# A change to a kernel

A Trainium2 kernel in raw Bass. Each change is traced through the code before it is run; then its result is given, and at the end why.

## The inputs

From the reference program:

~~~python
kernel_name = 'mk_seq_preln_d1_jaxref_r2_fc97ed'
_drawn_inputs = setup_inputs
def setup_inputs(seed: int=0):
    np.random.seed(seed)
    _w = jnp.asarray
    def _L0_attn_setup():
        import jax, jax.numpy as jnp
        import numpy as np
        EPS = 1e-08
        def unit_projection(x):
            f = jnp.fft.fft(x)
            f = f / (jnp.abs(f) + EPS)
            return jnp.fft.ifft(f).real
        def bind(a, b):
            return jnp.fft.ifft(jnp.fft.fft(a) * jnp.fft.fft(b)).real
        def unbind(s, a):
            return jnp.fft.ifft(jnp.fft.fft(s) * jnp.conj(jnp.fft.fft(a))).real
        key = jax.random.key(seed)
        B, S, D = (4, 2048, 512)
        ks = jax.random.split(key, 7)
        scale = 1.0 / np.sqrt(D)
        x = jax.random.normal(ks[0], (B, S, D), dtype=jnp.float32)
        Wq = jax.random.uniform(ks[1], (D, D), jnp.float32, -scale, scale)
        bq = jax.random.uniform(ks[2], (D,), jnp.float32, -scale, scale)
        Wk = jax.random.uniform(ks[3], (D, D), jnp.float32, -scale, scale)
        bk = jax.random.uniform(ks[4], (D,), jnp.float32, -scale, scale)
        Wv = jax.random.uniform(ks[5], (D, D), jnp.float32, -scale, scale)
        bv = jax.random.uniform(ks[6], (D,), jnp.float32, -scale, scale)
        return {'x': x, 'Wq': Wq, 'bq': bq, 'Wk': Wk, 'bk': bk, 'Wv': Wv, 'bv': bv}
    _L0_attn_in = _L0_attn_setup()
    def _L0_ffn_setup():
        import jax, jax.numpy as jnp
        import numpy as np
        DIM = 512
        DEPTH = 7
        PAR = 8
        N_NODES = 2 ** (DEPTH + 1) - 1
        WIDTH = PAR * N_NODES
        key = jax.random.key(seed)
        k1, k2, k3, k4 = jax.random.split(key, 4)
        init_k = float(np.sqrt(1.0 / DIM))
        init_k2 = float(np.sqrt(1.0 / ((DEPTH + 1) * PAR)))
        oldx = jax.random.normal(k1, (4, 1024, DIM), dtype=jnp.float32)
        W_in = jax.random.uniform(k2, (WIDTH, DIM), jnp.float32, -init_k, init_k)
        b_in = jax.random.uniform(k3, (WIDTH,), jnp.float32, -init_k, init_k)
        W_out = jax.random.uniform(k4, (DIM, WIDTH), jnp.float32, -init_k2, init_k2)
        return {'oldx': oldx, 'W_in': W_in, 'b_in': b_in, 'W_out': W_out}
    _L0_ffn_in = _L0_ffn_setup()
    _d = {'L0_attn_x': _L0_attn_in['x'], 'L0_attn_Wq': _L0_attn_in['Wq'], 'L0_attn_bq': _L0_attn_in['bq'], 'L0_attn_Wk': _L0_attn_in['Wk'], 'L0_attn_bk': _L0_attn_in['bk'], 'L0_attn_Wv': _L0_attn_in['Wv'], 'L0_attn_bv': _L0_attn_in['bv'], 'L0_ffn_W_in': _L0_ffn_in['W_in'], 'L0_ffn_b_in': _L0_ffn_in['b_in'], 'L0_ffn_W_out': _L0_ffn_in['W_out']}
    _x0 = _d['L0_attn_x']
    _d['L0_attn_x'] = jax.random.normal(jax.random.fold_in(jax.random.key(seed), 1), (2, 4096, 512), dtype=_x0.dtype)
    del _x0
    return _d
def setup_inputs(seed=0):
    import zlib
    import numpy as np
    out = dict(_drawn_inputs(seed))
    spreads = {}
    factors = {'L0_ffn_b_in': 5.354}
    for name, (base, spread) in spreads.items():
        noise = np.random.default_rng([zlib.crc32(name.encode()), seed]).standard_normal(out[name].shape)
        drawn = base * np.exp(spread * noise) if base else spread * noise
        out[name] = jnp.asarray(drawn.astype(out[name].dtype))
    for name, factor in factors.items():
        out[name] = (out[name] * factor).astype(out[name].dtype)
    return out
~~~

## The kernel

This version passes the check below. Parts that the changes do not touch are left out, as marked.

~~~python
from contextlib import ExitStack
import concourse.bass as bass
from concourse import mybir
P = 128
D = 512
KT = D // P
SEQ = 4096
TOK = 8192
T = 256
J = T // P
NB = TOK // T
SEQ_BLOCKS = SEQ // T
TREES = 8
NODES = 255
INNER = 127
WIDTH = TREES * 2 * P
HB = D // 2
NCOS = HB + 1
MIRRORED = list(range(NCOS)) + list(range(D - 1, NCOS - 1, -1))
ALU = mybir.AluOpType
ACT = mybir.ActivationFunctionType
F32 = mybir.dt.float32
F16 = mybir.dt.float16
I32 = mybir.dt.int32
AX_X = mybir.AxisListType.X
RMAX = bass.bass_isa.ReduceOp.max
X_SCALE = 2.0 ** 11
LN_EPS = 1e-5
UNIT_EPS = 1e-8
ONE_EXP = 1 << 23
TOP = 14
A_DOWN = 2.0 ** -10
TABLE_SCALE = 2.0 ** 14
IDFT_SCALE = 2.0 / D / TABLE_SCALE
Q, K, V, G_IN, G_OUT = range(5)
GROUPS = 5
SCALE_ORDER = (Q, G_IN, K, G_OUT, V)
TURN_Q, TURN_K, TURN_V, TURN_IN, TURN_OUT = (SCALE_ORDER.index(g) + 1 for g in (Q, K, V, G_IN, G_OUT))
PIECES = 4
PEEK_KEPT = 34
ARENA = 24064
class Pieces:
    count = 0
def build(nc, x, wq, wk, wv, b_qkv, w_in_t, b_in_t, w_out_t, dft, table_hi, table_lo, table_sp, ln_eps_d, ident_d, path_d,
          flags, keep_d, out):
    with ExitStack() as ctx:
        def sb(name, shape, dt=F32):
            return ctx.enter_context(nc.sbuf_tensor(name, shape, dt))
        def sem(name):
            return ctx.enter_context(nc.semaphore(name))
        wf_hi = sb("wf_hi", [P, 3, KT, D], F16)
        wf_lo = sb("wf_lo", [P, 3, KT, D], F16)
        win_mem = sb("win_mem", [P, KT * WIDTH])
        wout_mem = sb("wout_mem", [P, 2 * TREES * D])
        half = KT * WIDTH // 2
        win_hi = win_mem[:, 0:half].bitcast(F16).rearrange("p (k w) -> p k w", k=KT)
        win_lo = win_mem[:, half:].bitcast(F16).rearrange("p (k w) -> p k w", k=KT)
        wout_hi = wout_mem[:, 0:half].bitcast(F16).rearrange("p (m d) -> p m d", d=D)
# ... lines 59 to 64 left out
        flag = sb("flag", [P, 2])
        keep = sb("keep", [P, NB + 1])
        bias_f = sb("bias_f", [P, KT, 3])
        bias_im0 = sb("bias_im0", [P, 3])
        bias_in = sb("bias_in", [P, 2, TREES])
        thr = sb("thr", [P, TREES])
        eps_s = sb("eps_s", [P, 3])
        eps_sp = sb("eps_sp", [96, 1])
        ln_eps = sb("ln_eps", [P, 1])
        s_logit = sb("s_logit", [P, 1])
        s_act = sb("s_act", [P, 1])
        s_out = sb("s_out", [P, 1])
# ... lines 77 to 79 left out
        sc = sb("sc", [P, GROUPS])
        inv = sb("inv", [P, GROUPS])
        arena = sb("arena", [P, ARENA])
        spot = [0]
        def take(words):
            spot[0] += words
            return arena[:, spot[0] - words:spot[0]]
# ... lines 87 to 97 left out
        xr = take(J * D).rearrange("p (j d) -> p j d", j=J)
# ... lines 99 to 128 left out
        dft_s = ffn_mem[:, 0:2048].rearrange("p (k f) -> p k f", k=KT)
        wnat_s = ffn_mem[:, 2048:8192].rearrange("p (x k d) -> p x k d", x=3, k=KT)
        wout_s = ffn_mem
        peek_s = arena[:, 0:2 * TREES * D // 2]
        wf_s = arena[:, 4096:4096 + 3 * KT * D].rearrange("p (x k f) -> p x k f", x=3, k=KT)
        win_s = wout_mem[:, :]
        b_nat = sb("b_nat", [P, KT, 3])
        fb_s = sb("fb_s", [P, KT, 3])
        bank_a = [ctx.enter_context(nc.psum_tensor(f"bank_a{n}", [P, D], F32)) for n in range(3)]
        bank_b = [ctx.enter_context(nc.psum_tensor(f"bank_b{n}", [P, D], F32)) for n in range(2)]
        bank_c = [ctx.enter_context(nc.psum_tensor(f"bank_c{n}", [P, D], F32)) for n in range(3)]
        const_in = sem("const_in")
# ... lines 141 to 143 left out
        win_in = sem("win_in")
        peek_in = sem("peek_in")
        peek_abs = sem("peek_abs")
        wout_in = sem("wout_in")
        cleared = sem("cleared")
        fw_full = sem("fw_full")
        fw_copied = sem("fw_copied")
        fb_full = sem("fb_full")
        fb_copied = sem("fb_copied")
        scanned = sem("scanned")
        peak_kept = sem("peak_kept")
        grp_max = sem("grp_max")
        grp_all = sem("grp_all")
        grp_step = sem("grp_step")
        scaled = sem("scaled")
        consts_done = sem("consts_done")
        wf_hi_done = sem("wf_hi_done")
        wf_lo_done = sem("wf_lo_done")
# ... lines 162 to 224 left out
        def steps(eng, step):
            step(-1, False, True, True)
            step(0, True, True, True)
            with eng.Fori(1, NB - 2) as i:
                step(i, True, True, True)
            step(NB - 2, True, True, False)
            step(NB - 1, True, False, False)
        def chunks(flat):
            w = flat.shape[1] // PIECES
            return [flat[:, c * w:(c + 1) * w] for c in range(PIECES)]
        N_CONST = 7
        block = ctx.enter_context(nc.Block())
        @block.sync
        def _(sp):
            sp.dma_start(dft_s, dft.rearrange("(k p) f -> p k f", p=P)).then_inc(dft_in, 16)
            sp.dma_start(b_nat[:, :, :], b_qkv).then_inc(dft_in, 16)
            sp.dma_start(wnat_s[:, Q], wq.rearrange("(k p) d -> p k d", p=P)).then_inc(proj_in[Q], 16)
            sp.dma_start(ident[:, :], ident_d).then_inc(ident_in, 16)
            sp.dma_start(xa, x_v[0]).then_inc(x_loaded, 16)
            sp.dma_start(wnat_s[:, K], wk.rearrange("(k p) d -> p k d", p=P)).then_inc(proj_in[K], 16)
            sp.dma_start(wnat_s[:, V], wv.rearrange("(k p) d -> p k d", p=P)).then_inc(proj_in[V], 16)
            sp.dma_start(win_s.rearrange("p (k w) -> p k w", k=KT),
                         w_in_t.rearrange("(k p) w -> p k w", p=P)).then_inc(win_in, 16)
            sp.dma_start(bias_in[:, :, :], b_in_t.rearrange("p (c t) -> p c t", c=2)).then_inc(win_in, 16)
            sp.dma_start(path[:, :], path_d).then_inc(const_in, 16)
            sp.dma_start(flag[:, :], flags).then_inc(const_in, 16)
            sp.dma_start(keep[:, :], keep_d).then_inc(const_in, 16)
            sp.dma_start(tab_hi[:, :, :], table_hi.rearrange("(k p) n -> p k n", p=P)).then_inc(const_in, 16)
            sp.dma_start(tab_lo[:, :, :], table_lo.rearrange("(k p) n -> p k n", p=P)).then_inc(const_in, 16)
            sp.dma_start(tab_sp[:, :], table_sp).then_inc(const_in, 16)
            sp.dma_start(ln_eps[:, :], ln_eps_d).then_inc(const_in, 16)
            w_out_v = w_out_t.rearrange("(m p) d -> p m d", p=P)
            for h in range(2):
                if h:
                    sp.wait_ge(peak_kept, PEEK_KEPT)
                sp.dma_start(peek_s.rearrange("p (m d) -> p m d", d=D),
                             w_out_v[:, h * TREES:(h + 1) * TREES, :]).then_inc(peek_in, 16)
            sp.wait_ge(fw_full, 3 * KT)
            sp.wait_ge(fb_full, 1)
            sp.dma_start(wout_s.rearrange("p (m d) -> p m d", d=D), w_out_v).then_inc(wout_in, 16)
            def held(value):
                return value if isinstance(value, int) else sp.snap(sp.to_reg(value))
            def step(i, ffn, attn, nxt):
                n = i + 1
                normalised, copied, loaded = held(J * (n + 1)), held(16 * (n + 1)), held(16 * (n + 1))
                residual, first, second = held(J * i + J), held(J * i + 1), held(J * i + 2)
                if attn:
                    sp.wait_ge(consts_done, 1)
                    if ffn:
                        sp.wait_ge(x1_ready, residual)
                    sp.wait_ge(x_loaded, loaded)
                    sp.dma_start(xr, xa).then_inc(xr_ready, 16)
                if nxt:
                    sp.wait_ge(consts_done, 1)
                    sp.wait_ge(ln1_done, normalised)
                    sp.wait_ge(xr_ready, copied)
                    sp.dma_start(xa, x_v[n + 1]).then_inc(x_loaded, 16)
                if ffn:
                    for j, have in enumerate((first, second)):
                        sp.wait_ge(consts_done, 1)
                        sp.wait_ge(y_ready, have)
                        sp.dma_start(out_v[i][:, j, :], y[:, j, :]).then_inc(y_stored, 16)
            steps(sp, step)
            sp.wait_ge(y_stored, 16 * J * NB)
# ... lines 289 to 439 left out
        def _(act):
            def std(n, mv, rs, have, done):
                act.wait_ge(have, J * (n + 1))
                act.activation(rs[:, :], mv[:, :, 1], ACT.Sqrt, bias=ln_eps[:, 0:1],
                               scale=X_SCALE ** -2).then_inc(done, 1)
            def high(bank, dst, full, count, done):
                act.wait_ge(full, count)
                act.activation(dst, bank[:, :].rearrange("p (k t) -> p k t", k=2), ACT.Copy).then_inc(done, 1)
            def evac_re(n, q):
                act.wait_ge(proj_full, 6 * n + 2 * q + 1)
                for c in range(2):
                    ins = act.activation(raw[:, q, c, :], bank_a[0][:, c * T:(c + 1) * T], ACT.Identity,
                                         bias=bias_f[:, c, q:q + 1])
                ins.then_inc(raw_re, 1)
            def evac_im(n, q):
                act.wait_ge(proj_full, 6 * n + 2 * q + 2)
                act.activation(sp_raw[32 * q:32 * q + 1, :], bank_a[1][0:1, 0:T], ACT.Identity,
                               bias=bias_f[0:1, 2, q:q + 1])
                act.activation(raw[:, q, 2, :], bank_a[1][:, 0:T], ACT.Identity,
                               bias=bias_im0[:, q:q + 1], scale=flag[:, 0:1])
                act.activation(raw[:, q, 3, :], bank_a[1][:, T:2 * T], ACT.Identity,
                               bias=bias_f[:, 3, q:q + 1]).then_inc(raw_im, 1)
            def square(n, q):
                act.wait_ge(raw_re, 3 * n + q + 1)
                act.wait_ge(raw_im, 3 * n + q + 1)
                if q or not isinstance(n, int) or n:
                    act.wait_ge(ss_ready, 3 * n + q)
                act.activation(sq, raw[:, q], ACT.Square).then_inc(sq_ready, 1)
            def root(n, q):
                act.wait_ge(ss_ready, 3 * n + q + 1)
                act.activation(mag[:, q], mag[:, q], ACT.Sqrt).then_inc(root_ready, 1)
# ... lines 471 to 478 left out
            def act_high(i, t):
                act.wait_ge(masked_ready, TREES * i + t + 1)
                act.activation(a_hi[:, 2 * t:2 * t + 2, :],
                               masked[:, t % 2, :].rearrange("p (c t) -> p c t", c=2), ACT.Copy,
                               scale=s_act[:, 0:1]).then_inc(a_hi_ready, 1)
            def fold_copy(g):
                act.wait_ge(fw_full, g + 1)
                act.activation(wf_s[:, g // KT, g % KT, :], bank_c[g % 3][:, :], ACT.Copy).then_inc(fw_copied, 1)
            def weight_high(src, dst, g, turn, done):
                act.wait_ge(scaled, turn)
                act.activation(dst, src, ACT.Copy, scale=sc[:, g:g + 1]).then_inc(done, 1)
            def projection_high(q, turn):
                weight_high(wf_s[:, q].rearrange("p k f -> p (k f)"), wf_hi[:, q].rearrange("p k f -> p (k f)"),
                            q, turn, wf_hi_done)
            def win_high(c):
                weight_high(chunks(win_s)[c], chunks(win_hi.rearrange("p k w -> p (k w)"))[c], G_IN, TURN_IN,
                            win_hi_done)
            def wout_high(c):
                if c == 0:
                    act.wait_ge(win_hi_done, PIECES)
                    act.wait_ge(win_lo_done, PIECES)
                    act.wait_ge(wout_in, 16)
                weight_high(chunks(wout_s)[c], chunks(wout_hi.rearrange("p m d -> p (m d)"))[c], G_OUT, TURN_OUT,
                            wout_hi_done)
            fold_copy(0)
            act.wait_ge(const_in, 16 * N_CONST)
            std(0, mv1, rs1, ln1_mv, ln1_std)
            for g in (1, 2, 3, 4):
                fold_copy(g)
            for h in range(2):
                high(bank_b[h], xt_hi[:, 2 * h:2 * h + 2, :], t1_full, h + 1, xt_hi_ready)
            fold_copy(5)
            projection_high(Q, TURN_Q)
            for g, h in ((6, 0), (7, 1)):
                fold_copy(g)
                act.wait_ge(peek_in, 16 * (h + 1))
                act.activation(peek_s, peek_s, ACT.Abs).then_inc(peek_abs, 1)
            for g in (8, 9):
                fold_copy(g)
            projection_high(K, TURN_K)
            fold_copy(10)
            win_high(0)
            win_high(1)
            fold_copy(11)
            win_high(2)
            projection_high(V, TURN_V)
            win_high(3)
            act.wait_ge(consts_done, 1)
            act.wait_ge(wf_lo_done, 3)
            def step(i, ffn, attn, nxt):
                n = i + 1
                if ffn:
                    std(i, mv2, rs2, ln2_mv, ln2_std)
                if attn:
                    evac_re(n, Q)
                    evac_im(n, Q)
                    square(n, Q)
                    evac_re(n, K)
                    root(n, Q)
                    evac_im(n, K)
                    square(n, K)
                if ffn:
                    if isinstance(i, int) and i == 0:
                        act.wait_ge(wout_lo_done, PIECES)
                    for h in range(2):
                        high(bank_c[h], x2t_hi[:, 2 * h:2 * h + 2, :], t2_full, 2 * i + 1 + h, x2t_hi_ready)
                if nxt:
                    std(n + 1, mv1, rs1, ln1_mv, ln1_std)
                if attn:
                    evac_re(n, V)
                    root(n, K)
                    evac_im(n, V)
                    square(n, V)
                    act.activation(sp_den[:, :], sp_raw[:, :], ACT.Abs).then_inc(sp_abs_ready, 1)
                    root(n, V)
                    if not ffn:
                        for c in range(PIECES):
                            wout_high(c)
                if ffn:
                    for t in range(TREES):
                        silu(i, t)
                        if t:
                            act_high(i, t - 1)
                    act_high(i, TREES - 1)
                if nxt:
                    for h in range(2):
                        high(bank_c[h], xt_hi[:, 2 * h:2 * h + 2, :], t1_full, 2 * n + 3 + h, xt_hi_ready)
                if attn:
                    act.wait_ge(z_sum, n + 1)
                    act.activation(z_hi[:, 0:2, :], prod[:, 0], ACT.Copy).then_inc(z_hi_ready, 1)
                    act.activation(z_hi[:, 2:4, :], prod[:, 2], ACT.Copy).then_inc(z_hi_ready, 1)
            steps(act, step)
        @block.gpsimd
        def _(pool):
            pool.memset(mx[:, :, :, :], 0.0).then_inc(cleared, 1)
            pool.memset(sp_raw[:, :], 1.0)
            pool.memset(zero[:, :], 0.0)
            pool.memset(carry[:, :], 0.0)
            pool.memset(sp_carry[:, :], 0.0).then_inc(cleared, 1)
            for turn, g in enumerate(SCALE_ORDER):
                pool.wait_ge(grp_max, turn + 1)
                pool.partition_all_reduce(mxa[:, g:g + 1], mxp[:, g:g + 1], P, RMAX).then_inc(grp_all, 1)
            def sum_squares(n, q):
                pool.wait_ge(sq_ready, 3 * n + q + 1)
                pool.tensor_tensor(mag[:, q].rearrange("p c t -> p (c t)"), sq[:, 0:2].rearrange("p c t -> p (c t)"), sq[:, 2:4].rearrange("p c t -> p (c t)"), ALU.add).then_inc(ss_ready, 1)
            def add_eps(n, q):
                pool.wait_ge(consts_done, 1)
                pool.wait_ge(root_ready, 3 * n + q + 1)
                pool.tensor_scalar(mag[:, q], mag[:, q], eps_s[:, q:q + 1], 1.0, ALU.add, ALU.mult).then_inc(den_ready, 1)
            def step(i, ffn, attn, nxt):
                n = i + 1
                if attn:
                    for q in (Q, K):
                        sum_squares(n, q)
                        add_eps(n, q)
                    pool.wait_ge(rinv_ready, 6 * n + 2)
                    pool.tensor_tensor(raw[:, Q, 0:2], raw[:, Q, 0:2], mag[:, Q], ALU.mult)
                    pool.tensor_tensor(raw[:, Q, 2:4], raw[:, Q, 2:4], mag[:, Q], ALU.mult).then_inc(q_hat_ready, 1)
                    sum_squares(n, V)
                    add_eps(n, V)
                    pool.wait_ge(hat_ready, 2 * n + 2)
                    kr, ki, vr, vi = raw[:, K, 0:2], raw[:, K, 2:4], raw[:, V, 0:2], raw[:, V, 2:4]
                    if not isinstance(n, int) or n:
                        pool.wait_ge(z_hi_ready, 2 * n)
                        pool.wait_ge(z_lo_ready, n)
                    pool.tensor_tensor(prod[:, 0], kr, vr, ALU.mult)
                    pool.tensor_tensor(prod[:, 1], ki, vi, ALU.mult)
                    pool.tensor_tensor(prod[:, 2], kr, vi, ALU.mult)
                    pool.tensor_tensor(prod[:, 3], ki, vr, ALU.mult).then_inc(bound, 1)
                    pool.wait_ge(cum_ready, n + 1)
                    pool.wait_ge(q_hat_ready, n + 1)
                    qr, qi, sr, si = raw[:, Q, 0:2], raw[:, Q, 2:4], cum[:, 0:2], cum[:, 2:4]
                    pool.tensor_tensor(prod[:, 0], sr, qr, ALU.mult)
                    pool.tensor_tensor(prod[:, 1], si, qi, ALU.mult)
                    pool.tensor_tensor(prod[:, 2], si, qr, ALU.mult)
                    pool.tensor_tensor(prod[:, 3], sr, qi, ALU.mult).then_inc(z_prod, 1)
                    pool.wait_ge(z_prod, n + 1)
                    pool.tensor_tensor(prod[:, 0], prod[:, 0], prod[:, 1], ALU.add)
                    pool.tensor_tensor(prod[:, 2], prod[:, 2], prod[:, 3], ALU.subtract).then_inc(z_sum, 1)
                    pool.wait_ge(z_hi_ready, 2 * n + 1)
                    pool.wait_ge(z_sum, n + 1)
                    pool.tensor_tensor(z_lo[:, 0:2], prod[:, 0], z_hi[:, 0:2], ALU.subtract)
                    pool.wait_ge(z_hi_ready, 2 * n + 2)
                    pool.tensor_tensor(z_lo[:, 2:4], prod[:, 2], z_hi[:, 2:4], ALU.subtract).then_inc(z_lo_ready, 1)
            steps(pool, step)
        @block.vector
        def _(dve):
# ... lines 626 to 641 left out
            def low(bank, hi, lo, have, count, done):
                dve.wait_ge(have, count)
                dve.tensor_tensor(lo, bank[:, :].rearrange("p (k t) -> p k t", k=2), hi,
                                  ALU.subtract).then_inc(done, 1)
            def inverse(n, q, h):
                dve.wait_ge(den_ready, 3 * n + q + 1)
                dve.reciprocal(mag[:, q, h], mag[:, q, h]).then_inc(rinv_ready, 1)
            def scale(n, q):
                dve.wait_ge(rinv_ready, 6 * n + 2 * q + 2)
                dve.tensor_tensor(raw[:, q, 0:2], raw[:, q, 0:2], mag[:, q], ALU.mult)
                dve.tensor_tensor(raw[:, q, 2:4], raw[:, q, 2:4], mag[:, q], ALU.mult).then_inc(hat_ready, 1)
# ... lines 653 to 665 left out
            def running_sum(n):
                dve.wait_ge(bound, n + 1)
                if not isinstance(n, int) or n:
                    dve.wait_ge(carry_ready, 2 * n)
                for c in range(2):
                    dve.tensor_tensor_scan(cum[:, c, :], prod[:, 0, c], prod[:, 1, c], carry[:, c:c + 1],
                                           ALU.add, ALU.subtract)
                for c in range(2):
                    ins = dve.tensor_tensor_scan(cum[:, 2 + c, :], prod[:, 2, c], prod[:, 3, c],
                                                 carry[:, 2 + c:3 + c], ALU.add, ALU.add)
                ins.then_inc(cum_ready, 1)
                dve.wait_ge(sp_kv_ready, n + 1)
                dve.tensor_tensor_scan(sp_cum[:, :], sp_kv[:, :], zero[:, :], sp_carry[0:1, 0:1],
                                       ALU.add, ALU.add).then_inc(sp_cum_ready, 1)
                dve.wait_ge(cum_ready, n + 1)
                dve.wait_ge(sp_cum_ready, n + 1)
                kp = keep[:, bass.ds(n + 1, 1)]
                dve.tensor_scalar(carry[:, :], cum[:, :, T - 1], kp, None, ALU.mult).then_inc(carry_ready, 1)
                dve.tensor_scalar(sp_carry[:, :], sp_cum[:, T - 1:T], keep[0:1, bass.ds(n + 1, 1)], None,
                                  ALU.mult).then_inc(carry_ready, 1)
            def special_product(n):
                dve.tensor_tensor(sp_z[:, :], sp_cum[:, :], sp_hat[:, Q, :], ALU.mult).then_inc(sp_z_ready, 1)
                dve.wait_ge(sp_z_ready, n + 1)
                dve.tensor_scalar(sp_z_hi[:, :], sp_z[:, :], 1.0, None, ALU.mult).then_inc(sp_z_hi_ready, 1)
                dve.wait_ge(sp_z_hi_ready, n + 1)
                dve.tensor_tensor(sp_z_lo[:, :], sp_z[:, :], sp_z_hi[:, :], ALU.subtract).then_inc(sp_z_lo_ready, 1)
# ... lines 692 to 722 left out
            def result(i, j, bank):
                dve.wait_ge(out_full, J * i + j + 1)
                if not isinstance(i, int) or i:
                    dve.wait_ge(y_stored, 16 * (J * i - 1 + j) if j else 16 * J * i)
                dve.scalar_tensor_tensor(out=y[:, j, :], in0=bank[:, :], scalar=s_out[:, 0:1], in1=x1[:, j, :],
                                         op0=ALU.mult, op1=ALU.add).then_inc(y_ready, 1)
            pieces = Pieces()
            def peak(data0, data1, g, column, signed=True):
                n = data0.shape[-1]
                for least, op in enumerate((ALU.max, ALU.min) if signed else (ALU.max,)):
                    if pieces.count:
                        dve.wait_ge(peak_kept, pieces.count)
                    dve.tensor_tensor_scan(scan_out[:, 0:n], data0, data1, 0.0, op, op).then_inc(scanned, 1)
                    dve.wait_ge(scanned, pieces.count + 1)
                    dve.tensor_scalar(mx[:, g, least, column:column + 1], scan_out[:, n - 1:n],
                                      -1.0 if least else 1.0, None, ALU.mult).then_inc(peak_kept, 1)
                    pieces.count += 1
            def peak_of(flat, g, column, signed=True):
                n = flat.shape[1] // 2
                peak(flat[:, 0:n], flat[:, n:], g, column, signed)
            def fold_peak(g):
                dve.wait_ge(fw_copied, g + 1)
                peak_of(wf_s[:, g // KT, g % KT, :], g // KT, g % KT)
            def scale_group(g):
                turn = SCALE_ORDER.index(g)
                dve.wait_ge(peak_kept, pieces.count)
                dve.tensor_reduce(mxp[:, g:g + 1], mx[:, g, :, :].rearrange("p s c -> p (s c)"), AX_X, ALU.max).then_inc(grp_max, 1)
                dve.wait_ge(grp_all, turn + 1)
                e = mxa[:, g:g + 1].bitcast(I32)
                dve.tensor_scalar(e, e, 0x7F800000, None, ALU.bitwise_and).then_inc(grp_step, 1)
                dve.wait_ge(grp_step, 2 * turn + 1)
                dve.tensor_scalar(e, e, float(30 * ONE_EXP), None, ALU.max).then_inc(grp_step, 1)
                dve.wait_ge(grp_step, 2 * turn + 2)
                dve.tensor_scalar(inv[:, g:g + 1].bitcast(I32), e, -float(TOP * ONE_EXP), None, ALU.add)
                dve.tensor_scalar(sc[:, g:g + 1].bitcast(I32), e, -1.0, float((254 + TOP) * ONE_EXP), ALU.mult,
                                  ALU.add).then_inc(scaled, 1)
            def weight_low(src, hi, lo, g, have, count, done):
                dve.wait_ge(have, count)
                dve.wait_ge(scaled, SCALE_ORDER.index(g) + 1)
                dve.scalar_tensor_tensor(out=lo, in0=src, scalar=sc[:, g:g + 1], in1=hi, op0=ALU.mult,
                                         op1=ALU.subtract).then_inc(done, 1)
            def projection_low(q):
                weight_low(wf_s[:, q], wf_hi[:, q], wf_lo[:, q], q, wf_hi_done, q + 1, wf_lo_done)
            def win_low(c):
                weight_low(chunks(win_s)[c], chunks(win_hi.rearrange("p k w -> p (k w)"))[c],
                           chunks(win_lo.rearrange("p k w -> p (k w)"))[c], G_IN, win_hi_done, c + 1, win_lo_done)
            def wout_low(c):
                weight_low(chunks(wout_s)[c], chunks(wout_hi.rearrange("p m d -> p (m d)"))[c],
                           chunks(wout_lo.rearrange("p m d -> p (m d)"))[c], G_OUT, wout_hi_done, c + 1,
                           wout_lo_done)
            dve.wait_ge(fb_full, 1)
            dve.tensor_copy(fb_s[:, :, :].rearrange("p k x -> p (k x)"), bank_a[0][:, 0:3 * KT]).then_inc(fb_copied, 1)
            dve.wait_ge(fb_copied, 1)
            dve.wait_ge(cleared, 2)
            for q in (Q, K, V):
                peak(fb_s[:, 0:2, q], fb_s[:, 2:4, q], q, KT)
            fold_peak(0)
# ... lines 780 to 787 left out
                low(bank_b[h], xt_hi[:, 2 * h:2 * h + 2, :], xt_lo[:, 2 * h:2 * h + 2, :], xt_hi_ready, h + 1, xt_lo_ready)
            fold_peak(5)
            projection_low(Q)
            dve.wait_ge(win_in, 16 * 2)
            for c, piece in enumerate(chunks(win_s)):
                peak_of(piece, G_IN, c)
            peak(bias_in[:, 0, :], bias_in[:, 1, :], G_IN, PIECES)
            scale_group(G_IN)
            fold_peak(6)
            fold_peak(7)
            scale_group(K)
            for h in range(2):
                dve.wait_ge(peek_abs, h + 1)
                for c in range(2):
                    peak_of(peek_s[:, c * 2048:(c + 1) * 2048], G_OUT, 2 * h + c, signed=False)
                assert h or pieces.count == PEEK_KEPT
            scale_group(G_OUT)
            fold_peak(8)
            projection_low(K)
            fold_peak(9)
            fold_peak(10)
            win_low(0)
            win_low(1)
            fold_peak(11)
            scale_group(V)
            win_low(2)
            projection_low(V)
            dve.wait_ge(const_in, 16 * N_CONST)
            dve.wait_ge(scaled, GROUPS)
            for q in (Q, K, V):
                dve.tensor_scalar(bias_f[:, :, q], fb_s[:, :, q], sc[:, q:q + 1], X_SCALE, ALU.mult, ALU.mult)
                dve.tensor_scalar(eps_sp[32 * q:32 * q + 32, :], sc[32 * q:32 * q + 32, q:q + 1],
                                  UNIT_EPS * X_SCALE, None, ALU.mult)
            dve.tensor_scalar(thr[:, :], bias_in[:, 0, :], sc[:, G_IN:G_IN + 1], -X_SCALE, ALU.mult,
                              ALU.mult).then_inc(grp_step, 1)
            dve.tensor_scalar(s_out[:, :], inv[:, G_IN:G_IN + 1], inv[:, G_OUT:G_OUT + 1], 1.0 / A_DOWN, ALU.mult,
                              ALU.mult)
            dve.tensor_scalar(s_logit[:, :], inv[:, G_IN:G_IN + 1], 1.0 / X_SCALE, None, ALU.mult)
            dve.tensor_scalar(s_act[:, :], sc[:, G_IN:G_IN + 1], A_DOWN, None, ALU.mult)
            dve.tensor_scalar(eps_s[:, :], sc[:, 0:3], UNIT_EPS * X_SCALE, None, ALU.mult)
            dve.wait_ge(grp_step, 2 * GROUPS + 1)
            dve.tensor_scalar(thr[:, :], thr[:, :], flag[:, 1:2], None, ALU.subtract)
            dve.tensor_scalar(bias_im0[:, :], bias_f[:, 2, :], flag[:, 0:1], None, ALU.mult).then_inc(consts_done, 1)
            win_low(3)
            def step(i, ffn, attn, nxt):
                n = i + 1
                between = {0: lambda: inverse(n, K, 0), 1: lambda: inverse(n, K, 1), 2: lambda: scale(n, K),
# ... lines 835 to 848 left out
                if attn:
                    for h in range(2):
                        inverse(n, Q, h)
                if ffn:
                    for h in range(2):
                        low(bank_c[h], x2t_hi[:, 2 * h:2 * h + 2, :], x2t_lo[:, 2 * h:2 * h + 2, :], x2t_hi_ready,
                            2 * i + 1 + h, x2t_lo_ready)
# ... lines 856 to 874 left out
                if attn:
                    special_inverse(n)
                    special_unit(n)
                    if not ffn:
                        for c in (0, 1):
                            wout_low(c)
                    running_sum(n)
                    if not ffn:
                        for c in (2, 3):
                            wout_low(c)
                    special_product(n)
                if ffn:
                    result(i, 0, bank_c[2])
                    result(i, 1, bank_b[0])
            steps(dve, step)
def constants():
# ... lines 891 to 919 left out
    keep = np.ones((P, NB + 1), np.float32)
    keep[:, ::SEQ_BLOCKS] = 0.0
    return {"dft": fwd.astype(np.float32), "table_hi": hi, "table_lo": lo, "table_sp": special,
            "ln_eps": np.full((P, 1), LN_EPS * X_SCALE ** -2, np.float32),
            "ident": np.eye(P, dtype=np.float32), "path": path, "flags": flags, "keep": keep}
def kernel(L0_attn_x, L0_attn_Wq, L0_attn_bq, L0_attn_Wk, L0_attn_bk, L0_attn_Wv, L0_attn_bv, L0_ffn_W_in,
           L0_ffn_b_in, L0_ffn_W_out):
# ... lines 927 to 929 left out
    def tile_columns(b):
        return np.ascontiguousarray(np.asarray(b).reshape(KT, P).T)
    def padded(w):
        return np.insert(w, INNER, 0, axis=-1)
# ... lines 934 to 939 left out
        "b_qkv": np.ascontiguousarray(np.stack([tile_columns(b) for b in (L0_attn_bq, L0_attn_bk, L0_attn_bv)], 2)),
# ... lines 941 to 947 left out
    aps = [nc.dram_tensor(f"in_{name}", a.shape, mybir.dt.from_np(a.dtype), kind="ExternalInput").ap()
           for name, a in arrays.items()]
    out = nc.dram_tensor("out", (TOK, D), F32, kind="ExternalOutput").ap()
# ... lines 951 to 956 left out
~~~

## The check

Each version is built for the chip and then run in the instruction-level simulator with its race detector on. The run must end, and the outputs must be finite and agree with the reference within bounds. A version can fail by a data race, a semaphore race, a deadlock, NaN or inf, wrong values, a read of memory that it has not written, or a refusal by the build. The simulator fills memory that was never written with NaN and refuses most reads of bytes that still belong to an earlier tile.

## Change 1, to the kernel above

~~~diff
--- before.py
+++ after.py
@@ -34,14 +34,14 @@
 IDFT_SCALE = 2.0 / D / TABLE_SCALE
 Q, K, V, G_IN, G_OUT = range(5)
 GROUPS = 5
-SCALE_ORDER = (Q, G_IN, K, G_OUT, V)
-TURN_Q, TURN_K, TURN_V, TURN_IN, TURN_OUT = (SCALE_ORDER.index(g) + 1 for g in (Q, K, V, G_IN, G_OUT))
 PIECES = 4
-PEEK_KEPT = 34
+FOLD_KEPT = [6 + g + 1 for g in range(7)] + [15, 17, 19, 23, 25]
+WIN_KEPT = [14, 16, 18, 20]
+PEEK_KEPT = 28
 ARENA = 24064
 class Pieces:
     count = 0
-def build(nc, x, wq, wk, wv, b_qkv, w_in_t, b_in_t, w_out_t, dft, table_hi, table_lo, table_sp, ln_eps_d, ident_d, path_d,
+def build(nc, x, wq, wk, wv, b_qkv, w_in_t, b_in_t, w_out_t, dft, table_hi, table_lo, table_sp, ident_d, path_d,
           flags, keep_d, out):
     with ExitStack() as ctx:
         def sb(name, shape, dt=F32):
@@ -129,7 +129,9 @@
         dft_s = ffn_mem[:, 0:2048].rearrange("p (k f) -> p k f", k=KT)
         wnat_s = ffn_mem[:, 2048:8192].rearrange("p (x k d) -> p x k d", x=3, k=KT)
         wout_s = ffn_mem
-        peek_s = arena[:, 0:2 * TREES * D // 2]
+        peek_s = win_mem[:, :]
+        fold_abs = xr.rearrange("p j d -> p (j d)")
+        win_abs = arena[:, 0:4096]
         wf_s = arena[:, 4096:4096 + 3 * KT * D].rearrange("p (x k f) -> p x k f", x=3, k=KT)
         win_s = wout_mem[:, :]
         b_nat = sb("b_nat", [P, KT, 3])
@@ -148,6 +150,10 @@
         cleared = sem("cleared")
         fw_full = sem("fw_full")
         fw_copied = sem("fw_copied")
+        fold_abs_ready = sem("fold_abs_ready")
+        win_abs_ready = sem("win_abs_ready")
+        biases_scaled = sem("biases_scaled")
+        ffn_consts_done = sem("ffn_consts_done")
         fb_full = sem("fb_full")
         fb_copied = sem("fb_copied")
         scanned = sem("scanned")
@@ -232,7 +238,7 @@
         def chunks(flat):
             w = flat.shape[1] // PIECES
             return [flat[:, c * w:(c + 1) * w] for c in range(PIECES)]
-        N_CONST = 7
+        N_CONST = 6
         block = ctx.enter_context(nc.Block())
         @block.sync
         def _(sp):
@@ -252,13 +258,8 @@
             sp.dma_start(tab_hi[:, :, :], table_hi.rearrange("(k p) n -> p k n", p=P)).then_inc(const_in, 16)
             sp.dma_start(tab_lo[:, :, :], table_lo.rearrange("(k p) n -> p k n", p=P)).then_inc(const_in, 16)
             sp.dma_start(tab_sp[:, :], table_sp).then_inc(const_in, 16)
-            sp.dma_start(ln_eps[:, :], ln_eps_d).then_inc(const_in, 16)
             w_out_v = w_out_t.rearrange("(m p) d -> p m d", p=P)
-            for h in range(2):
-                if h:
-                    sp.wait_ge(peak_kept, PEEK_KEPT)
-                sp.dma_start(peek_s.rearrange("p (m d) -> p m d", d=D),
-                             w_out_v[:, h * TREES:(h + 1) * TREES, :]).then_inc(peek_in, 16)
+            sp.dma_start(peek_s.rearrange("p (m d) -> p m d", d=D), w_out_v).then_inc(peek_in, 16)
             sp.wait_ge(fw_full, 3 * KT)
             sp.wait_ge(fb_full, 1)
             sp.dma_start(wout_s.rearrange("p (m d) -> p m d", d=D), w_out_v).then_inc(wout_in, 16)
@@ -482,47 +483,63 @@
                                masked[:, t % 2, :].rearrange("p (c t) -> p c t", c=2), ACT.Copy,
                                scale=s_act[:, 0:1]).then_inc(a_hi_ready, 1)
             def fold_copy(g):
-                act.wait_ge(fw_full, g + 1)
                 act.activation(wf_s[:, g // KT, g % KT, :], bank_c[g % 3][:, :], ACT.Copy).then_inc(fw_copied, 1)
-            def weight_high(src, dst, g, turn, done):
-                act.wait_ge(scaled, turn)
+            def weight_high(src, dst, g, done):
+                act.wait_ge(scaled, g + 1)
                 act.activation(dst, src, ACT.Copy, scale=sc[:, g:g + 1]).then_inc(done, 1)
-            def projection_high(q, turn):
+            def projection_high(q):
+                act.wait_ge(fw_copied, KT * (q + 1))
                 weight_high(wf_s[:, q].rearrange("p k f -> p (k f)"), wf_hi[:, q].rearrange("p k f -> p (k f)"),
-                            q, turn, wf_hi_done)
+                            q, wf_hi_done)
             def win_high(c):
-                weight_high(chunks(win_s)[c], chunks(win_hi.rearrange("p k w -> p (k w)"))[c], G_IN, TURN_IN,
+                if c == 0:
+                    act.wait_ge(peak_kept, PEEK_KEPT)
+                weight_high(chunks(win_s)[c], chunks(win_hi.rearrange("p k w -> p (k w)"))[c], G_IN,
                             win_hi_done)
             def wout_high(c):
                 if c == 0:
                     act.wait_ge(win_hi_done, PIECES)
                     act.wait_ge(win_lo_done, PIECES)
                     act.wait_ge(wout_in, 16)
-                weight_high(chunks(wout_s)[c], chunks(wout_hi.rearrange("p m d -> p (m d)"))[c], G_OUT, TURN_OUT,
+                weight_high(chunks(wout_s)[c], chunks(wout_hi.rearrange("p m d -> p (m d)"))[c], G_OUT,
                             wout_hi_done)
-            fold_copy(0)
-            act.wait_ge(const_in, 16 * N_CONST)
+            def fold_magnitude(g):
+                if g >= 2:
+                    act.wait_ge(peak_kept, FOLD_KEPT[g - 2])
+                act.activation(fold_abs[:, (g % 2) * D:(g % 2 + 1) * D], bank_c[g % 3][:, :],
+                               ACT.Abs).then_inc(fold_abs_ready, 1)
+            def fold_tile(g):
+                act.wait_ge(fw_full, g + 1)
+                fold_magnitude(g)
+                fold_copy(g)
+            def win_magnitude(c):
+                if c == 0:
+                    act.wait_ge(peak_kept, FOLD_KEPT[5])
+                    act.wait_ge(win_in, 16 * 2)
+                if c >= 2:
+                    act.wait_ge(peak_kept, WIN_KEPT[c - 2])
+                act.activation(win_abs[:, (c % 2) * 2048:(c % 2 + 1) * 2048], chunks(win_s)[c], ACT.Abs).then_inc(win_abs_ready, 1)
+            def peek_magnitude(c):
+                act.wait_ge(peek_in, 16)
+                act.activation(chunks(peek_s)[c], chunks(peek_s)[c], ACT.Abs).then_inc(peek_abs, 1)
+            fold_tile(0)
+            act.wait_ge(cleared, 2)
             std(0, mv1, rs1, ln1_mv, ln1_std)
             for g in (1, 2, 3, 4):
-                fold_copy(g)
+                fold_tile(g)
             for h in range(2):
                 high(bank_b[h], xt_hi[:, 2 * h:2 * h + 2, :], t1_full, h + 1, xt_hi_ready)
-            fold_copy(5)
-            projection_high(Q, TURN_Q)
-            for g, h in ((6, 0), (7, 1)):
-                fold_copy(g)
-                act.wait_ge(peek_in, 16 * (h + 1))
-                act.activation(peek_s, peek_s, ACT.Abs).then_inc(peek_abs, 1)
-            for g in (8, 9):
-                fold_copy(g)
-            projection_high(K, TURN_K)
-            fold_copy(10)
-            win_high(0)
-            win_high(1)
-            fold_copy(11)
-            win_high(2)
-            projection_high(V, TURN_V)
-            win_high(3)
+            fold_tile(5)
+            projection_high(Q)
+            for g, c in ((6, 0), (7, 1), (8, 2), (9, 3)):
+                fold_tile(g)
+                win_magnitude(c)
+            projection_high(K)
+            fold_tile(10)
+            peek_magnitude(0)
+            fold_tile(11)
+            peek_magnitude(1)
+            projection_high(V)
             act.wait_ge(consts_done, 1)
             act.wait_ge(wf_lo_done, 3)
             def step(i, ffn, attn, nxt):
@@ -533,13 +550,18 @@
                     evac_re(n, Q)
                     evac_im(n, Q)
                     square(n, Q)
+                    if not ffn:
+                        peek_magnitude(2)
                     evac_re(n, K)
                     root(n, Q)
                     evac_im(n, K)
                     square(n, K)
+                    if not ffn:
+                        peek_magnitude(3)
                 if ffn:
                     if isinstance(i, int) and i == 0:
                         act.wait_ge(wout_lo_done, PIECES)
+                        act.wait_ge(ffn_consts_done, 1)
                     for h in range(2):
                         high(bank_c[h], x2t_hi[:, 2 * h:2 * h + 2, :], t2_full, 2 * i + 1 + h, x2t_hi_ready)
                 if nxt:
@@ -553,7 +575,7 @@
                     root(n, V)
                     if not ffn:
                         for c in range(PIECES):
-                            wout_high(c)
+                            win_high(c)
                 if ffn:
                     for t in range(TREES):
                         silu(i, t)
@@ -564,20 +586,29 @@
                     for h in range(2):
                         high(bank_c[h], xt_hi[:, 2 * h:2 * h + 2, :], t1_full, 2 * n + 3 + h, xt_hi_ready)
                 if attn:
+                    if not ffn:
+                        wout_high(0)
+                        wout_high(1)
                     act.wait_ge(z_sum, n + 1)
                     act.activation(z_hi[:, 0:2, :], prod[:, 0], ACT.Copy).then_inc(z_hi_ready, 1)
                     act.activation(z_hi[:, 2:4, :], prod[:, 2], ACT.Copy).then_inc(z_hi_ready, 1)
+                    if not ffn:
+                        wout_high(2)
+                        wout_high(3)
             steps(act, step)
         @block.gpsimd
         def _(pool):
             pool.memset(mx[:, :, :, :], 0.0).then_inc(cleared, 1)
+            pool.memset(ln_eps[:, :], LN_EPS * X_SCALE ** -2).then_inc(cleared, 1)
             pool.memset(sp_raw[:, :], 1.0)
             pool.memset(zero[:, :], 0.0)
             pool.memset(carry[:, :], 0.0)
             pool.memset(sp_carry[:, :], 0.0).then_inc(cleared, 1)
-            for turn, g in enumerate(SCALE_ORDER):
-                pool.wait_ge(grp_max, turn + 1)
+            def over_partitions(g):
+                pool.wait_ge(grp_max, g + 1)
                 pool.partition_all_reduce(mxa[:, g:g + 1], mxp[:, g:g + 1], P, RMAX).then_inc(grp_all, 1)
+            for g in (Q, K, V, G_IN):
+                over_partitions(g)
             def sum_squares(n, q):
                 pool.wait_ge(sq_ready, 3 * n + q + 1)
                 pool.tensor_tensor(mag[:, q].rearrange("p c t -> p (c t)"), sq[:, 0:2].rearrange("p c t -> p (c t)"), sq[:, 2:4].rearrange("p c t -> p (c t)"), ALU.add).then_inc(ss_ready, 1)
@@ -594,6 +625,8 @@
                     pool.wait_ge(rinv_ready, 6 * n + 2)
                     pool.tensor_tensor(raw[:, Q, 0:2], raw[:, Q, 0:2], mag[:, Q], ALU.mult)
                     pool.tensor_tensor(raw[:, Q, 2:4], raw[:, Q, 2:4], mag[:, Q], ALU.mult).then_inc(q_hat_ready, 1)
+                    if not ffn:
+                        over_partitions(G_OUT)
                     sum_squares(n, V)
                     add_eps(n, V)
                     pool.wait_ge(hat_ready, 2 * n + 2)
@@ -737,28 +770,36 @@
                     dve.tensor_scalar(mx[:, g, least, column:column + 1], scan_out[:, n - 1:n],
                                       -1.0 if least else 1.0, None, ALU.mult).then_inc(peak_kept, 1)
                     pieces.count += 1
-            def peak_of(flat, g, column, signed=True):
+            def peak_of(flat, g, column):
                 n = flat.shape[1] // 2
-                peak(flat[:, 0:n], flat[:, n:], g, column, signed)
+                peak(flat[:, 0:n], flat[:, n:], g, column, signed=False)
             def fold_peak(g):
-                dve.wait_ge(fw_copied, g + 1)
-                peak_of(wf_s[:, g // KT, g % KT, :], g // KT, g % KT)
+                dve.wait_ge(fold_abs_ready, g + 1)
+                peak_of(fold_abs[:, (g % 2) * D:(g % 2 + 1) * D], g // KT, g % KT)
+                assert pieces.count == FOLD_KEPT[g]
+            def win_peak(c):
+                dve.wait_ge(win_abs_ready, c + 1)
+                peak_of(win_abs[:, (c % 2) * 2048:(c % 2 + 1) * 2048], G_IN, c)
+                assert pieces.count == WIN_KEPT[c]
+            def peek_peak(c):
+                dve.wait_ge(peek_abs, c + 1)
+                peak_of(chunks(peek_s)[c], G_OUT, c)
+                assert c < PIECES - 1 or pieces.count == PEEK_KEPT
             def scale_group(g):
-                turn = SCALE_ORDER.index(g)
                 dve.wait_ge(peak_kept, pieces.count)
                 dve.tensor_reduce(mxp[:, g:g + 1], mx[:, g, :, :].rearrange("p s c -> p (s c)"), AX_X, ALU.max).then_inc(grp_max, 1)
-                dve.wait_ge(grp_all, turn + 1)
+                dve.wait_ge(grp_all, g + 1)
                 e = mxa[:, g:g + 1].bitcast(I32)
                 dve.tensor_scalar(e, e, 0x7F800000, None, ALU.bitwise_and).then_inc(grp_step, 1)
-                dve.wait_ge(grp_step, 2 * turn + 1)
+                dve.wait_ge(grp_step, 2 * g + 1)
                 dve.tensor_scalar(e, e, float(30 * ONE_EXP), None, ALU.max).then_inc(grp_step, 1)
-                dve.wait_ge(grp_step, 2 * turn + 2)
+                dve.wait_ge(grp_step, 2 * g + 2)
                 dve.tensor_scalar(inv[:, g:g + 1].bitcast(I32), e, -float(TOP * ONE_EXP), None, ALU.add)
                 dve.tensor_scalar(sc[:, g:g + 1].bitcast(I32), e, -1.0, float((254 + TOP) * ONE_EXP), ALU.mult,
                                   ALU.add).then_inc(scaled, 1)
             def weight_low(src, hi, lo, g, have, count, done):
                 dve.wait_ge(have, count)
-                dve.wait_ge(scaled, SCALE_ORDER.index(g) + 1)
+                dve.wait_ge(scaled, g + 1)
                 dve.scalar_tensor_tensor(out=lo, in0=src, scalar=sc[:, g:g + 1], in1=hi, op0=ALU.mult,
                                          op1=ALU.subtract).then_inc(done, 1)
             def projection_low(q):
@@ -773,7 +814,7 @@
             dve.wait_ge(fb_full, 1)
             dve.tensor_copy(fb_s[:, :, :].rearrange("p k x -> p (k x)"), bank_a[0][:, 0:3 * KT]).then_inc(fb_copied, 1)
             dve.wait_ge(fb_copied, 1)
-            dve.wait_ge(cleared, 2)
+            dve.wait_ge(cleared, 1)
             for q in (Q, K, V):
                 peak(fb_s[:, 0:2, q], fb_s[:, 2:4, q], q, KT)
             fold_peak(0)
@@ -788,47 +829,40 @@
                 low(bank_b[h], xt_hi[:, 2 * h:2 * h + 2, :], xt_lo[:, 2 * h:2 * h + 2, :], xt_hi_ready, h + 1, xt_lo_ready)
             fold_peak(5)
             projection_low(Q)
-            dve.wait_ge(win_in, 16 * 2)
-            for c, piece in enumerate(chunks(win_s)):
-                peak_of(piece, G_IN, c)
+            for c, g in enumerate((6, 7, 8, 9)):
+                fold_peak(g)
+                if g == 7:
+                    scale_group(K)
+                win_peak(c)
             peak(bias_in[:, 0, :], bias_in[:, 1, :], G_IN, PIECES)
-            scale_group(G_IN)
-            fold_peak(6)
-            fold_peak(7)
-            scale_group(K)
-            for h in range(2):
-                dve.wait_ge(peek_abs, h + 1)
-                for c in range(2):
-                    peak_of(peek_s[:, c * 2048:(c + 1) * 2048], G_OUT, 2 * h + c, signed=False)
-                assert h or pieces.count == PEEK_KEPT
-            scale_group(G_OUT)
-            fold_peak(8)
             projection_low(K)
-            fold_peak(9)
             fold_peak(10)
-            win_low(0)
-            win_low(1)
+            peek_peak(0)
             fold_peak(11)
             scale_group(V)
-            win_low(2)
+            peek_peak(1)
             projection_low(V)
             dve.wait_ge(const_in, 16 * N_CONST)
-            dve.wait_ge(scaled, GROUPS)
             for q in (Q, K, V):
-                dve.tensor_scalar(bias_f[:, :, q], fb_s[:, :, q], sc[:, q:q + 1], X_SCALE, ALU.mult, ALU.mult)
+                dve.wait_ge(scaled, q + 1)
+                ins = dve.tensor_scalar(bias_f[:, :, q], fb_s[:, :, q], sc[:, q:q + 1], X_SCALE, ALU.mult, ALU.mult)
                 dve.tensor_scalar(eps_sp[32 * q:32 * q + 32, :], sc[32 * q:32 * q + 32, q:q + 1],
                                   UNIT_EPS * X_SCALE, None, ALU.mult)
-            dve.tensor_scalar(thr[:, :], bias_in[:, 0, :], sc[:, G_IN:G_IN + 1], -X_SCALE, ALU.mult,
-                              ALU.mult).then_inc(grp_step, 1)
-            dve.tensor_scalar(s_out[:, :], inv[:, G_IN:G_IN + 1], inv[:, G_OUT:G_OUT + 1], 1.0 / A_DOWN, ALU.mult,
-                              ALU.mult)
-            dve.tensor_scalar(s_logit[:, :], inv[:, G_IN:G_IN + 1], 1.0 / X_SCALE, None, ALU.mult)
-            dve.tensor_scalar(s_act[:, :], sc[:, G_IN:G_IN + 1], A_DOWN, None, ALU.mult)
+            ins.then_inc(biases_scaled, 1)
             dve.tensor_scalar(eps_s[:, :], sc[:, 0:3], UNIT_EPS * X_SCALE, None, ALU.mult)
-            dve.wait_ge(grp_step, 2 * GROUPS + 1)
-            dve.tensor_scalar(thr[:, :], thr[:, :], flag[:, 1:2], None, ALU.subtract)
+            dve.wait_ge(biases_scaled, 1)
             dve.tensor_scalar(bias_im0[:, :], bias_f[:, 2, :], flag[:, 0:1], None, ALU.mult).then_inc(consts_done, 1)
-            win_low(3)
+            scale_group(G_IN)
+            def feed_forward_constants():
+                dve.wait_ge(scaled, GROUPS)
+                dve.tensor_scalar(thr[:, :], bias_in[:, 0, :], sc[:, G_IN:G_IN + 1], -X_SCALE, ALU.mult,
+                                  ALU.mult).then_inc(biases_scaled, 1)
+                dve.tensor_scalar(s_out[:, :], inv[:, G_IN:G_IN + 1], inv[:, G_OUT:G_OUT + 1], 1.0 / A_DOWN,
+                                  ALU.mult, ALU.mult)
+                dve.tensor_scalar(s_logit[:, :], inv[:, G_IN:G_IN + 1], 1.0 / X_SCALE, None, ALU.mult)
+                dve.tensor_scalar(s_act[:, :], sc[:, G_IN:G_IN + 1], A_DOWN, None, ALU.mult)
+                dve.wait_ge(biases_scaled, 2)
+                dve.tensor_scalar(thr[:, :], thr[:, :], flag[:, 1:2], None, ALU.subtract).then_inc(ffn_consts_done, 1)
             def step(i, ffn, attn, nxt):
                 n = i + 1
                 between = {0: lambda: inverse(n, K, 0), 1: lambda: inverse(n, K, 1), 2: lambda: scale(n, K),
@@ -849,6 +883,9 @@
                 if attn:
                     for h in range(2):
                         inverse(n, Q, h)
+                    if not ffn:
+                        peek_peak(2)
+                        peek_peak(3)
                 if ffn:
                     for h in range(2):
                         low(bank_c[h], x2t_hi[:, 2 * h:2 * h + 2, :], x2t_lo[:, 2 * h:2 * h + 2, :], x2t_hi_ready,
@@ -876,13 +913,18 @@
                     special_inverse(n)
                     special_unit(n)
                     if not ffn:
+                        scale_group(G_OUT)
+                        feed_forward_constants()
                         for c in (0, 1):
+                            win_low(c)
+                    running_sum(n)
+                    if not ffn:
+                        for c in (2, 3):
+                            win_low(c)
+                    special_product(n)
+                    if not ffn:
+                        for c in range(PIECES):
                             wout_low(c)
-                    running_sum(n)
-                    if not ffn:
-                        for c in (2, 3):
-                            wout_low(c)
-                    special_product(n)
                 if ffn:
                     result(i, 0, bank_c[2])
                     result(i, 1, bank_b[0])
@@ -920,7 +962,6 @@
     keep = np.ones((P, NB + 1), np.float32)
     keep[:, ::SEQ_BLOCKS] = 0.0
     return {"dft": fwd.astype(np.float32), "table_hi": hi, "table_lo": lo, "table_sp": special,
-            "ln_eps": np.full((P, 1), LN_EPS * X_SCALE ** -2, np.float32),
             "ident": np.eye(P, dtype=np.float32), "path": path, "flags": flags, "keep": keep}
 def kernel(L0_attn_x, L0_attn_Wq, L0_attn_bq, L0_attn_Wk, L0_attn_bk, L0_attn_Wv, L0_attn_bv, L0_ffn_W_in,
            L0_ffn_b_in, L0_ffn_W_out):
~~~

### Trace

1. The diff, in its order.
- Constants: `SCALE_ORDER` and the `TURN_*` names go; `FOLD_KEPT`, `WIN_KEPT` and `PEEK_KEPT = 28` arrive. `build` loses `ln_eps_d`.
- Buffers: `peek_s` moves to `win_mem`, `fold_abs` is laid on `xr`, `win_abs` on `arena[:, 0:4096]`.
- Semaphores: four new ones. `N_CONST` becomes 6.
- SP: the `ln_eps` load goes, and one peek DMA replaces two.
- ACT: `fold_tile`, `win_magnitude`, `peek_magnitude`; weight conversions move into step -1.
- Pool: `ln_eps` memset; `over_partitions` for Q, K, V, G_IN, with G_OUT inside step -1.
- DVE: peaks read magnitudes, groups are scaled in index order, and `scale_group(G_OUT)`, `feed_forward_constants`, `win_low` and `wout_low` move into step -1.
- Host: the `ln_eps` array goes.

2. Do the constants match the peak counts? The three bias peaks are signed, which gives 6. Folds 0 to 5 give 7 to 12, fold 6 gives 13, win 0 gives 14, fold 7 gives 15, win 1 gives 16, fold 8 gives 17, win 2 gives 18, fold 9 gives 19, win 3 gives 20. The `bias_in` peak is signed: 22. Fold 10 gives 23, peek 0 gives 24, fold 11 gives 25, peek 1 gives 26, peek 2 gives 27, peek 3 gives 28. `FOLD_KEPT` is 7..13, 15, 17, 19, 23, 25; `WIN_KEPT` is 14, 16, 18, 20. Every assert holds.

3. `const_in`: `path`, `flag`, `keep`, `tab_hi`, `tab_lo`, `tab_sp` give 6 × 16 = 96, which equals `16 * N_CONST`. `ln_eps` is now written by the second Pool memset, and ACT waits `cleared` at 2 before `std`. DVE needs only `mx`, the first memset, at `cleared` 1. The later memsets of `zero`, `carry` and `sp_raw` precede the all-reduces that DVE waits for through `grp_all` before `consts_done`. How `build` receives its arrays lies in omitted lines of `kernel`.

4. Fold buffers. `fold_abs` is 2 × 512 words, the size of `xr`. ACT writes half `g % 2` for g = 2 only after `peak_kept` 7, so the DVE scan of fold 0 is finished; for g = 11 it waits `FOLD_KEPT[9]` = 19, after fold 9. SP writes `xr` only after `consts_done`, issued by DVE behind all fold peaks. Where `xr` lies relative to `wf_s` and `win_abs` depends on omitted `take` lines and is not judged.

5. Does `projection_high` still read finished `wf_s` data? It waits `fw_copied` at 4, 8, 12; folds 0–3, 0–7 and 0–11 precede those calls on ACT. `projection_low` waits `wf_hi_done`, which carries that order to DVE.

6. `peek_s` over `win_mem`: 16 × 512 = 8192 words equals `KT * WIDTH` = 8192. `win_high(0)` waits `peak_kept` 28, the last peek peak, before overwriting. `wout_high(0)` waits `win_hi_done` and `win_lo_done` at 4 before overwriting `win_s` in `wout_mem`. That storage order is sound.

7. Group counters. Before the steps, DVE scales Q (the call is in omitted lines), K, V and G_IN, which brings `grp_max` to 4, and Pool serves the same order. `grp_step` reaches 8. `scaled` reaches 4. The fifth `grp_max` increment can come only from `scale_group(G_OUT)`.

8. Peek magnitudes in step -1. DVE waits `peek_abs` 3 and 4 after `inverse(n, Q, h)`. ACT issues magnitude 2 after `square(n, Q)` and magnitude 3 after `square(n, K)`. `square(0, K)` waits `ss_ready` 1, from Pool's `sum_squares(0, Q)`; `root(0, Q)` waits the same value. Nothing on that path visibly needs DVE beyond work already issued, so these two waits can be met.

9. Now the Pool stream in step -1, n = 0:
- `sum_squares` and `add_eps` for Q and K: `den_ready` = 2.
- `pool.wait_ge(rinv_ready, 2)`, met by the two `inverse(0, Q, h)` calls.
- the two Q products, `q_hat_ready` = 1.
- `over_partitions(G_OUT)`: `pool.wait_ge(grp_max, g + 1)`, that is `grp_max` ≥ 5.
- only then `sum_squares(n, V)` and `add_eps(n, V)`, which would raise `den_ready` to 3.
Can `grp_max` reach 5 at that point? DVE's call stands after `special_inverse(n)` and `special_unit(n)`. The question is whether DVE must pass V's normalisation first.

10. The DVE lines before that call are partly omitted, but the printed waits fix the order. `running_sum(0)` begins with `dve.wait_ge(bound, 1)`. `bound` comes from Pool after `pool.wait_ge(hat_ready, 2 * n + 2)`, so `hat_ready` must be 2. The printed source of `hat_ready` is DVE's `scale(n, q)`, and Q is scaled by Pool, so the two are K and V. `scale(0, V)` waits `rinv_ready` ≥ 6, hence both `inverse(0, V, h)`, each of which begins with `dve.wait_ge(den_ready, 3 * n + q + 1)` = 3. Between `scale_group(G_OUT)` and `running_sum(n)` stand only `feed_forward_constants()` and `win_low(0)`, `win_low(1)`, none of which inverts or scales V. V's inverse and scale are therefore earlier in DVE's stream than `scale_group(G_OUT)`.

11. Were they instead after `running_sum`, could the cycle disappear? No: `running_sum` itself would then wait for `bound`, which waits for `hat_ready` 2. Either placement stops.

12. The cycle closes: Pool is held at `grp_max` ≥ 5, which DVE supplies after `inverse(0, V, 0)`; DVE is held there at `den_ready` ≥ 3, which Pool supplies after `over_partitions(G_OUT)`. Could ACT break it? ACT's `root(0, V)` waits `ss_ready` 3, which is Pool's `sum_squares(0, V)` behind the same wait, so ACT stops too. `win_high(0)` stands after it. The Trainium skill's page "Debugging Trainium Hangs" names an unsatisfiable set of semaphore waits as a usual cause of a kernel hang.

13. Did the old text have this? There all five reductions ran on Pool before its steps, and DVE fed `grp_max` to 5 before its own steps, so no step wait depended on it. The later conversions need no judgement: with `ss_ready` stuck at 2, ACT never reaches `win_high` or `wout_high`.

14. Weighing. Counts, storage reuse and initialisation close, apart from the unseen `arena` placement, where a possible overlap stays unproved. The Pool–DVE cycle in step -1 does not depend on timing and occurs on every schedule. The forecast is that the run stops in the first attention block, with Pool waiting for the fifth group maximum and DVE waiting for V's denominator.

Verdict before the run: it deadlocks (chance of passing: 4 in 100).

### Result

The version deadlocked.

~~~text
DeadlockException: Deadlock detected!
simulate(): machine quiescent with 22 timeline(s) still parked — deadlock:
  core 0 I-2587: parked on SemWait { wait: SyncWait { sync_type: semaphore, id: 146, ant_name: Some("ss_ready"), wait_mode: sem_ge_imm, wait_value: Some(3), wait_reg: None }, receive_overhead_ns: 8 }
  core 0 I-3063: parked on SemWait { wait: SyncWait { sync_type: semaphore, id: 121, ant_name: Some("grp_max"), wait_mode: sem_ge_imm, wait_value: Some(5), wait_reg: None }, receive_overhead_ns: 35 }
  core 0 I-3467: parked on SemWait { wait: SyncWait { sync_type: semaphore, id: 148, ant_name: Some("den_ready"), wait_mode: sem_ge_imm, wait_value: Some(3), wait_reg: None }, receive_overhead_ns: 7 }
[cut]
~~~

## Trying a fix

Steps 9 to 12 found this. Pool waits for `grp_max` 5, DVE for `den_ready` 3, and ACT for `ss_ready` 3 in `root(0, V)`. The group-out reduction must follow Pool's V work; after `bound` it still precedes Pool's `cum_ready` wait. The message is cut.

~~~diff
--- before.py
+++ after.py
@@ -626,6 +626,4 @@
                     pool.tensor_tensor(raw[:, Q, 0:2], raw[:, Q, 0:2], mag[:, Q], ALU.mult)
                     pool.tensor_tensor(raw[:, Q, 2:4], raw[:, Q, 2:4], mag[:, Q], ALU.mult).then_inc(q_hat_ready, 1)
-                    if not ffn:
-                        over_partitions(G_OUT)
                     sum_squares(n, V)
                     add_eps(n, V)
@@ -639,4 +637,6 @@
                     pool.tensor_tensor(prod[:, 2], kr, vi, ALU.mult)
                     pool.tensor_tensor(prod[:, 3], ki, vr, ALU.mult).then_inc(bound, 1)
+                    if not ffn:
+                        over_partitions(G_OUT)
                     pool.wait_ge(cum_ready, n + 1)
                     pool.wait_ge(q_hat_ready, n + 1)
~~~

Pool now supplies `den_ready` 3 and `bound` 1 before it waits for `grp_max` 5. DVE can finish V, reach `scale_group(G_OUT)`, receive `grp_all` 5 and go on to `running_sum(0)`. No count changes. The risk left is a fault that the stop hid, in the moved weight conversions, the left-out PE waits or the unseen arena layout; the printed waits for those conversions close. Chance of passing: 83 in 100.

The patched version passed the check.

The pass confirms that the run now gets past all three parked waits and that the moved weight conversions meet no fault that the check sees; the patched version was not run on a chip. The patch cures the fault and gives up no part of the change: the group-out reduction stays in step -1, later in Pool's stream. By the printed waits, directly after `add_eps(n, V)` would also do (not run).

## Why change 1 failed

The rule, from the code and the message: an engine's stream stops at a wait, so the increment must not need a later instruction of that stream. Before the change Pool finished all five reductions ahead of its steps, and DVE fed them ahead of its own. The Trainium skill's hang page lists unsatisfiable waits as a cause of hangs, so a chip would likely hang too (not run).

The trace in hindsight. The forecast before the run was right. Step 12 decided it, resting on steps 9 and 10. Step 1 is false in a point that the verdict does not use: it says that `wout_low` moves into step -1, but the kernel before the change already called it there, around `running_sum(n)`, and the change only moves it behind `special_product(n)`. ACT's `wout_high` was in that step too, so of the weight conversions only the `win` ones are new there. Step 1 is also too wide where it says that DVE's peaks read magnitudes: the bias peaks still read signed values, as step 2 counts them. Step 10 rested on left-out DVE lines for the place of V's inverse and deduced it from `bound` and `hat_ready`; the parked `den_ready` wait confirms it. Step 11 covers the other placement soundly. Step 7 took the scaling call for Q from left-out lines; a wait parked at 5 rather than lower agrees with it. Step 4 left open where `xr` lies. The patched version leaves that layout as it was and passed, so the check found no fault in it, though the print does not show the placement.

To carry over. When a cross-engine reduction moves from setup into a pipelined step, list what the waiting engine still owes after the wait, and check that the producer needs none of it before its increment.
